# A change to a kernel

A Trainium2 kernel in raw Bass. Each change is traced through the code before it is run; then its result is given, and at the end why.

## The inputs

From the reference program:

~~~python
kernel_name = 'mk_xattn_ffn_d2_seqx_r4_78aa73'
~~~

The reference program's inputs, by name, type and shape:

~~~text
x: float32 [8, 512, 256]
ctx_512: float32 [8, 512, 128]
L0_xattn_Wq: float32 [256, 256]
L0_xattn_bq: float32 [256]
L0_xattn_Wk: float32 [128, 256]
L0_xattn_bk: float32 [256]
L0_xattn_Wv: float32 [128, 256]
L0_xattn_bv: float32 [256]
L0_xattn_Wo: float32 [256, 256]
L0_xattn_bo: float32 [256]
L0_ffn_router_w: float32 [256, 8]
L0_ffn_router_b: float32 [8]
L0_ffn_w1: float32 [8, 256, 1024]
L0_ffn_b1: float32 [8, 1024]
L0_ffn_w2: float32 [8, 1024, 256]
L0_ffn_b2: float32 [8, 256]
L1_xattn_Wq: float32 [256, 256]
L1_xattn_Wkv: float32 [512, 128]
L1_xattn_Wo: float32 [256, 256]
L1_ffn_w_gate: float32 [704, 256]
L1_ffn_w_up: float32 [704, 256]
L1_ffn_w_down: float32 [256, 704]
~~~

## The kernel

This version passes the check below. Parts that the changes do not touch are left out, as marked.

~~~python
from contextlib import ExitStack
import concourse.bass as bass
from concourse import mybir
F32 = mybir.dt.float32
F32R = mybir.dt.float32r
I32 = mybir.dt.int32
U32 = mybir.dt.uint32
ALU = mybir.AluOpType
ACT = mybir.ActivationFunctionType
AX_X = mybir.AxisListType.X
P = 128
B, S, D, C = 8, 512, 256, 128
NT = B * S // P
TB = S // P
H, DH = 16, 16
HG, G = 4, H // 4
KD = D // P
# ... lines 18 to 26 left out
class Chain:
    def __init__(self, eng, sem, count=0):
        self.eng, self.sem, self.count = eng, sem, count
    def then(self, ins):
        ins.then_inc(self.sem, 1)
        self.count += 1
        self.eng.wait_ge(self.sem, self.count)
# ... lines 34 to 87 left out
class AttentionWeights:
# ... lines 89 to 108 left out
            self.bq, self.bk = sb("bq", [P, KD]), sb("bk", [P, KD])
            self.bv, self.bo = sb("bv", [P, D]), sb("bo", [P, D])
            bq_in, bk_in, bv_in, bo_in = biases
            self.plain = [(self.bq[:, :], bq_in), (self.bk[:, :], bk_in),
                          (self.bv[:, :], bv_in.partition_broadcast(P)), (self.bo[:, :], bo_in.partition_broadcast(P))]
    def stage(self, ctx):
        self.raws = [ctx.enter_context(self.nc.sbuf_tensor(f"raw{i}_{self.tag}", list(hi.shape), F32))
                     for i, (_, hi, _) in enumerate(self.parts)]
        self.raw_load = [ctx.enter_context(self.nc.semaphore(f"raw_load{i}_{self.tag}"))
                         for i in range(len(self.parts))]
        self.plain_load = ctx.enter_context(self.nc.semaphore(f"plain_load_{self.tag}"))
        self.hi_ready = ctx.enter_context(self.nc.semaphore(f"hi_ready_{self.tag}"))
    def blank(self, eng):
        for base in (0, HALF_ROWS):
            eng.memset(self.ks[base + 32:base + 64, :, :].bitcast(F32), 1.0)
    def load(self, sp):
        for raw, done, (src, _, _) in zip(self.raws, self.raw_load, self.parts):
            sp.dma_start(raw[...], src).then_inc(done, 16)
        for dst, src in self.plain:
            sp.dma_start(dst, src).then_inc(self.plain_load, 16)
        if self.plain:
            sp.wait_ge(self.plain_load, 16 * len(self.plain))
    def split(self, dve):
        for i, (raw, done, (_, hi, lo)) in enumerate(zip(self.raws, self.raw_load, self.parts)):
            dve.wait_ge(done, 16)
            self.nc.vector.tensor_copy(hi, raw[...]).then_inc(self.hi_ready, 1)
            dve.wait_ge(self.hi_ready, i + 1)
            self.nc.vector.tensor_tensor(lo, raw[...], hi.bitcast(F32), ALU.subtract)
def first_stage(nc, x_sb, shift, rstd, x_in, x_load, ident_load, weights):
    with ExitStack() as ctx:
        stats = Stats(nc, ctx, "a0", x_sb, shift, rstd)
        weights.stage(ctx)
        with nc.Block() as block:
            @block.sync
            def _(sp):
                for b in range(B):
                    sp.dma_start(x_sb[:, b * TB:(b + 1) * TB, :],
                                 x_in[b].rearrange("(t p) d -> p t d", p=P)).then_inc(x_load[b], 16)
                dst, src, done = ident_load
                sp.dma_start(dst, src).then_inc(done, 16)
                weights.load(sp)
                sp.wait_ge(done, 16)
            @block.gpsimd
            def _(pool):
                weights.blank(nc.gpsimd)
            @block.vector
            def _(dve):
                for t in range(NT):
                    if t % TB == 0:
                        dve.wait_ge(x_load[t // TB], 16)
                    stats.of_tile(t)
                weights.split(dve)
                stats.finish(dve)
            @block.scalar
            def _(act):
                stats.root(act)
def maxima_of(g):
    return [(g, 2 * pl + half, t) for pl in range(HG // 2) for t in range(TB) for half in range(2)]
def plan_step_slots():
    maxima = [("MX", *args) for g in (2, 3) for args in maxima_of(g)]
    maxima += [("MX'", *args) for g in (0, 1) for args in maxima_of(g)]
    counts = [[2, 1, 1, 1, 1, 2, 1, 2], [2, 2, 3, 2, 2, 2, 2, 3], [2, 2, 3, 2, 2, 2, 2, 3], [2, 2, 2, 2, 2, 2, 2, 3]]
    others = {
        (0, 1): [("ZT'", 0)], (0, 2): [("ZT'", 1)], (0, 3): [("K'", 0)], (0, 4): [("K'", 1)],
        (0, 5): [("MT", 1)], (0, 6): [("OTprev", 3)], (0, 7): [("Q'", 0)],
        (1, 0): [("Q'", 1)], (1, 1): [("V'", 0)], (1, 2): [("V'", 1)], (1, 3): [("OZprev", 0)], (1, 4): [("OZprev", 1)],
        (1, 5): [("MT", 2)], (1, 6): [("OT", 0)],
        (2, 0): [("WOprev", 0)], (2, 1): [("WOprev", 1)], (2, 5): [("MT", 3)], (2, 6): [("OT", 1)],
        (3, 3): [("MT'", 0)], (3, 6): [("OT", 2)],
    }
    assert sum(map(sum, counts)) == len(maxima)
    plan = []
    for g in range(G):
        for u in range(UNITS):
# ... lines 183 to 189 stand in the diff
    def __init__(self, slots, after=None, first=False, last=False):
        self.slots, self.n, self.at = [], {"mx": 0, "act": 0, "dve": 0}, {}
        banks = list(after.banks) if after else [None] * SIDE_BANKS
        self.bank = after.bank if after else 0
        for key, tasks in slots:
            kept = []
            for name, *args in tasks:
                if first and name.endswith("prev") or last and name.endswith("'"):
                    continue
                name = name.replace("'", "").replace("prev", "")
                reader = READER[name]
                n = self.n[reader]
                kept.append((n, name, tuple(args), self.bank, banks.pop(0)))
                self.at[(name, *args)] = n
                self.n[reader] += 1
                banks.append((reader, n + 1))
                self.bank = (self.bank + 1) % SIDE_BANKS
            self.slots.append((key, kept))
        self.banks = [(reader, count - self.n[reader]) for reader, count in banks]
def plus(before, n, times=1):
    return {k: before[k] + n[k] * times for k in n}
def attention(nc, x_sb, ident, shift, rstd, ctxT, w, tag, background=()):
    wq_hi, wq_lo, wk_hi, wk_lo, wv_hi, wv_lo, wo_hi, wo_lo = \
        w.wq_hi, w.wq_lo, w.wk_hi, w.wk_lo, w.wv_hi, w.wv_lo, w.wo_hi, w.wo_lo
    bq, bk, bv, bo = w.bq, w.bk, w.bv, w.bo
    qs, ks = w.qs, w.ks
    with ExitStack() as ctx:
        def sb(name, shape, dt=F32):
            return ctx.enter_context(nc.sbuf_tensor(f"{name}_{tag}", shape, dt))
        def sem(name):
            return ctx.enter_context(nc.semaphore(f"{name}_{tag}"))
        q_hi, q_lo = sb("q_hi", [P, KD, S], F32R), sb("q_lo", [P, KD, S], F32R)
        k_hi, k_lo = sb("k_hi", [P, KD, S], F32R), sb("k_lo", [P, KD, S], F32R)
        z = sb("z", [P, TB, D])
        zT_hi, zT_lo = sb("zT_hi", [P, KD, S], F32R), sb("zT_lo", [P, KD, S], F32R)
        c_raw = sb("c_raw", [P, S])
        c_hi, c_lo = sb("c_hi", [P, S], F32R), sb("c_lo", [P, S], F32R)
        v_new = sb("v_new", [P, TB, D])
        v_ones = sb("v_ones", [P, TB, H, 32])
        probs = sb("probs", [P, TB, HG, S])
        turned = sb("turned", [P, KD, S])
        oT_sb = sb("oT_sb", [P, S])
        rsum = sb("rsum", [P, TB, HG])
        o = sb("o", [P, TB, D])
        oz_hi, oz_lo = sb("oz_hi", [P, KD, S], F32R), sb("oz_lo", [P, KD, S], F32R)
        mx = sb("mx", [P, G, HG * TB])
        mrow = sb("mrow", [HG * TB, P], F32R)
        rows = {name: nc.dram_tensor(f"rows{name}_{tag}", [B, PAIRS_OF_HEADS, 2, PARTS, S], F32).ap() for name in "QK"}
        s_bank = [ctx.enter_context(nc.psum_tensor(f"s_bank{i}_{tag}", [P, 2, S], F32)) for i in range(2)]
        o_bank = ctx.enter_context(nc.psum_tensor(f"o_bank_{tag}", [P, S], F32))
        side_bank = [ctx.enter_context(nc.psum_tensor(f"side_bank{i}_{tag}", [P, S], F32))
                     for i in range(SIDE_BANKS)]
        full = {r: sem(f"full_{r}") for r in ("mx", "act", "dve")}
        free = {r: sem(f"free_{r}") for r in ("mx", "act", "dve")}
        split_z = sem("split_z")
        split_oz = sem("split_oz")
        split_k = sem("split_k")
        split_q = sem("split_q")
        past_wait = sem("past_wait")
        s_full = sem("s_full")
        exp_done = sem("exp_done")
        pv_done = sem("pv_done")
        o_copied = sem("o_copied")
        z_ready = sem("z_ready")
        c_load = sem("c_load")
        hi_made = sem("hi_made")
        c_high = sem("c_high")
        c_ready = sem("c_ready")
        v_ready = sem("v_ready")
        bo_added = sem("bo_added")
        spread_out = {name: sem(f"spread_{name}") for name in "QK"}
        stacked = [sem(f"stacked{g}") for g in range(G)]
        m_landed = [sem(f"m_landed{g}") for g in range(G)]
        rsum_made = sem("rsum_made")
        pro = Tasks([(None, [("K", 0), ("K", 1), ("ZT", 0), ("ZT", 1), ("Q", 0), ("Q", 1), ("V", 0), ("V", 1)]
                      + [("MX", *args) for args in maxima_of(0)] + [("MT", 0)]
                      + [("MX", *args) for args in maxima_of(1)])])
        t_first = Tasks(plan_step_slots(), pro, first=True)
        t_loop = Tasks(plan_step_slots(), t_first)
        t_last = Tasks(plan_step_slots(), t_loop, last=True)
        epi = Tasks([(None, [("OT", 3), ("OZ", 0), ("OZ", 1), ("WO", 0), ("WO", 1)])], t_last)
        assert (t_loop.bank, t_loop.banks) == (t_first.bank, t_first.banks)
        before_loop = plus(pro.n, t_first.n)
        before_last = plus(before_loop, t_loop.n, B - 2)
        at_end = plus(before_last, t_last.n)
        def over_batches(eng, body):
            body(0, t_first, pro.n, True, False)
            with eng.Fori(0, B - 3) as i:
                body(i + 1, t_loop, {r: i * t_loop.n[r] + before_loop[r] for r in before_loop}, False, False)
            body(B - 2, t_loop, plus(before_loop, t_loop.n, B - 3), False, False)
            body(B - 1, t_last, before_last, False, True)
        def has_two_more(b):
            return not isinstance(b, int) or b + 2 < B
        block = ctx.enter_context(nc.Block())
        @block.sync
        def _(sp):
            def load_context(b):
                sp.dma_start(c_raw[:, :], ctxT[bass.ds(b, 1)].rearrange("a p s -> p (a s)")).then_inc(c_load, 16)
            def spread(b, name):
                parts = (q_hi, q_hi, q_lo) if name == "Q" else (k_hi, k_lo, k_hi)
                for part, src in enumerate(parts):
                    for m in range(KD):
                        dst = rows[name][bass.ds(b, 1), 4 * m:4 * m + 4, :, part * DH:(part + 1) * DH, :]
                        sp.dma_start(dst.rearrange("a q h d s -> (a q h) d s"),
                                     src[:, m, :].bitcast(F32)).then_inc(spread_out[name], 16)
            def stack(b, g):
                for name, dst in (("Q", qs), ("K", ks)):
                    for half in range(2):
                        src = rows[name][bass.ds(b, 1), 2 * g:2 * g + 2, half, :, :]
                        base = HALF_ROWS * half
                        sp.dma_start(dst[base:base + PARTS, 2 * g:2 * g + 2, :].bitcast(F32),
                                     src.rearrange("a q r s -> r (a q) s")).then_inc(stacked[g], 16)
            def max_row(n, g):
                sp.wait_ge(free["dve"], n + 1)
                for half in range(2):
                    row = HALF_ROWS * half + MROW
                    sp.dma_start(qs[row:row + 1, 2 * g:2 * g + 2, :].rearrange("a p (t q) -> a (p t) q", q=P)
                                 .bitcast(F32),
                                 mrow[8 * half:8 * half + 8, :].bitcast(F32)).then_inc(m_landed[g], 16)
            load_context(0)
            sp.wait_ge(split_k, 1)
            spread(0, "K")
            sp.wait_ge(split_q, 1)
            spread(0, "Q")
            for name in "KQ":
                sp.wait_ge(spread_out[name], SPREAD)
            for g in range(3):
                stack(0, g)
            max_row(pro.at[("MT", 0)], 0)
            sp.wait_ge(c_ready, 1)
            load_context(1)
            for dst, src, done in background:
                sp.dma_start(dst, src).then_inc(done, 16)
            def body(b, tasks, before, first, last):
                if has_two_more(b):
                    sp.wait_ge(c_ready, b + 2)
                    load_context(b + 2)
                if not first:
                    sp.wait_ge(s_full, b * 32)
                stack(b, 3)
                for (g, u), slot in tasks.slots:
                    for n, name, args, _, _ in slot:
                        if name == "MT":
                            max_row(before["dve"] + n, args[0])
                    if last:
                        continue
                    if (g, u) == (0, 5):
                        sp.wait_ge(split_k, b + 2)
                        spread(b + 1, "K")
                    if (g, u) == (1, 0):
                        sp.wait_ge(split_q, b + 2)
                        spread(b + 1, "Q")
                    if (g, u) in ((1, 5), (1, 7), (2, 7)):
                        free_group = {(1, 5): 0, (1, 7): 1, (2, 7): 2}[g, u]
                        sp.wait_ge(s_full, b * 32 + (free_group + 1) * UNITS)
                        if free_group == 0:
                            for name in "KQ":
                                sp.wait_ge(spread_out[name], b * SPREAD + 2 * SPREAD)
                        stack(b + 1, free_group)
            over_batches(sp, body)
# ... lines 350 to 368 stand in the diff
                pool.wait_ge(z_ready, b * TB + TB)
                xb = x_sb[:, bass.ds(b * TB, TB), :]
# ... lines 371 to 379 stand in the diff
                highs = 3 if first else b * 4 + 2
                if not first:
                    pool.wait_ge(pv_done, b * 16)
                pool.wait_ge(free["act"], before["act"])
                v4 = v_new[:, :, :].rearrange("p t (h d) -> p t h d", h=H)
                if not w.biased:
                    pool.sem_inc(past_wait, 1)
                    made = nc.gpsimd.tensor_copy(v_ones[:, :, :, 0:DH], v4)
                else:
# ... lines 389 to 406 stand in the diff
                act.wait_ge(full["act"], n + 1)
                i = args[0]
                if name == "V":
                    done = nc.scalar.activation(v_new[:, 2 * i:2 * i + 2, :],
                                                helper[:, :].rearrange("p (t n) -> p t n", t=2), ACT.Copy)
                elif name in ("ZT", "OZ"):
                    done = nc.scalar.activation(turned[:, i, :], helper[:, :], ACT.Copy)
                else:
                    dst, bias = (q_lo, bq) if name == "Q" else (k_lo, bk)
                    if not w.biased:
                        done = nc.scalar.activation(dst[:, i, :].bitcast(F32), helper[:, :], ACT.Copy)
                    else:
# ... lines 419 to 427 stand in the diff
                nc.scalar.activation(oT_sb[:, :], o_bank[:, :], ACT.Copy).then_inc(o_copied, 1)
            def normalise(b, t):
                nt = b * TB + t
# ... lines 431 to 444 stand in the diff
                for (g, u), slot in tasks.slots:
                    kt, pl = divmod(u, 2)
                    act.wait_ge(s_full, b * 32 + (g * UNITS + u + 1))
                    if pl == 0 and not (first and g == 0):
                        act.wait_ge(pv_done, b * 16 + (4 * g + kt - 3))
                    nc.scalar.activation(probs[:, kt, 2 * pl:2 * pl + 2, :], s_bank[u % 2][:, :, :], ACT.Exp,
                                         scale=SCALE).then_inc(exp_done, 1)
                    if u == 3 and not (first and g == 0):
                        turned_before = 0 if g == 0 else tasks.at.get(("OT", (g - 2) % G), -1) + 1
                        copy_group(b, g, before["dve"] + turned_before)
                    for n, name, args, bank, _ in slot:
# ... lines 456 to 463 stand in the diff
                if args[0] != 0:
                    return
                if name == "Q":
                    act.wait_ge(spread_out["Q"], b * SPREAD + SPREAD)
                elif name == "K":
                    act.wait_ge(spread_out["K"], b * SPREAD + SPREAD)
                elif name == "ZT" and not first:
                    act.wait_ge(split_z, b + 1)
                elif name == "OZ":
                    act.wait_ge(split_z, (B if last else b + 2))
                elif name == "V":
                    act.wait_ge(v_ready, b + 1)
            over_batches(act, body)
            copy_group(B, 0, at_end["dve"])
            for _, slot in epi.slots:
                for n, name, args, bank, _ in slot:
                    if READER[name] == "act":
                        if args[0] == 0:
                            act.wait_ge(split_oz, B - 1)
# ... lines 483 to 493 stand in the diff
                at = (h % 2) * 2 * TB + (h // 2) * TB + t
                nc.vector.tensor_reduce(mx[:, g, at:at + 1], side_bank[bank][:, :], AX_X,
                                        ALU.max).then_inc(free["mx"], 1)
            def read(n, name, args, helper, b, groups):
                dve.wait_ge(full["dve"], n + 1)
                if name == "MT":
                    if groups is not None:
                        dve.wait_ge(m_landed[(args[0] - 1) % G], groups * 2)
                    done = nc.vector.tensor_scalar(mrow[:, :], helper[0:HG * TB, 0:P], -1.0, None, ALU.mult)
                elif name == "OT":
                    g = args[0]
                    hv = helper[:, :].rearrange("p (t h e) -> p t h e", t=TB, h=HG)
                    dve.wait_ge(free["dve"], n)
                    nc.vector.reciprocal(rsum[:, :, :], hv[:, :, :, DH]).then_inc(rsum_made, 1)
                    dve.wait_ge(rsum_made, groups + 1)
                    done = nc.vector.tensor_tensor(
                        o[:, :, g * 64:(g + 1) * 64].rearrange("p t (h d) -> p t h d", h=HG), hv[:, :, :, 0:DH],
                        rsum[:, :, :].unsqueeze(3).broadcast_to([P, TB, HG, DH]), ALU.mult)
                else:
                    if w.biased:
                        dve.wait_ge(bo_added, b + 1)
                    xt = x_sb[:, bass.ds(b * TB + 2 * args[0], 2), :]
                    done = nc.vector.tensor_tensor(xt, helper[:, :].rearrange("p (t n) -> p t n", t=2), xt, ALU.add)
                done.then_inc(free["dve"], 1)
            for _, slot in pro.slots:
                for n, name, args, bank, _ in slot:
                    if name == "MX":
# ... lines 521 to 528 stand in the diff
                        if name == "MX":
                            maximum(before["mx"] + n, bank, args)
                        elif name == "MT":
# ... lines 532 to 544 stand in the diff
        def _(pe):
            def three(out, hi_w, lo_w, hi_x, lo_x, start, stop):
                nc.tensor.matmul(out, hi_w, hi_x, start=start, stop=False)
                nc.tensor.matmul(out, hi_w, lo_x, start=False, stop=False)
                return nc.tensor.matmul(out, lo_w, hi_x, start=False, stop=stop)
            def bank_free(prior, before):
                if prior is not None:
                    reader, count = prior
                    pe.wait_ge(free[reader], before[reader] + count)
            def score_rows(args, bank, b):
                g, h, t = args
                if h == 0 and t == 0:
                    pe.wait_ge(stacked[g], b * 64 + 64)
                rows_of = slice(HALF_ROWS * (h % 2), HALF_ROWS * (h % 2) + PARTS)
                pair = 2 * g + h // 2
                nc.tensor.matmul(side_bank[bank][:, :], qs[rows_of, pair, t * P:(t + 1) * P], ks[rows_of, pair, :],
                                 start=True, stop=True).then_inc(full["mx"], 1)
            def fill(name, args, a, b, groups, due):
                i = args[0]
                if name == "ZT":
                    if i == 0:
                        pe.wait_ge(z_ready, b * TB + TB)
                    for t in range(TB):
                        done = nc.tensor.transpose(a[:, t * P:(t + 1) * P], z[:, t, i * P:(i + 1) * P], ident)
                elif name == "Q":
                    if i == 0:
                        pe.wait_ge(split_z, b + 1)
                    ms = slice(i * P, (i + 1) * P)
                    for k in range(KD):
                        done = three(a[:, :], wq_hi[:, k, ms], wq_lo[:, k, ms], zT_hi[:, k, :], zT_lo[:, k, :],
                                     k == 0, k == KD - 1)
                elif name == "K":
                    if i == 0:
                        pe.wait_ge(c_ready, b + 1)
                    ms = slice(i * P, (i + 1) * P)
                    done = three(a[:, :], wk_hi[:, ms], wk_lo[:, ms], c_hi[:, :], c_lo[:, :], True, True)
                elif name == "V":
                    for j in range(2):
                        ts = slice((2 * i + j) * P, (2 * i + j + 1) * P)
                        done = three(a[:, j * D:(j + 1) * D], c_hi[:, ts], c_lo[:, ts], wv_hi[:, :], wv_lo[:, :],
                                     True, True)
                elif name == "MT":
                    pe.wait_ge(free["mx"], due)
                    done = nc.tensor.transpose(a[0:HG * TB, 0:P], mx[:, i, :], ident)
                elif name == "OT":
                    pe.wait_ge(o_copied, groups + 1)
                    for t in range(TB):
                        done = nc.tensor.transpose(a[:, t * P:(t + 1) * P], oT_sb[:, t * P:(t + 1) * P], ident)
                elif name == "OZ":
                    if i == 0:
                        pe.wait_ge(free["dve"], due)
                    for t in range(TB):
                        done = nc.tensor.transpose(a[:, t * P:(t + 1) * P], o[:, t, i * P:(i + 1) * P], ident)
                else:
                    if i == 0:
                        pe.wait_ge(split_oz, b + 1)
                    for j in range(2):
                        ts = slice((2 * i + j) * P, (2 * i + j + 1) * P)
                        for k in range(KD):
                            done = three(a[:, j * D:(j + 1) * D], oz_hi[:, k, ts], oz_lo[:, k, ts], wo_hi[:, k, :],
                                         wo_lo[:, k, :], k == 0, k == KD - 1)
                done.then_inc(full[READER[name]], 1)
            def quad(g, kt):
                for h in range(HG):
                    done = nc.tensor.matmul(o_bank[32 * h:32 * h + 32, :], v_ones[:, kt, HG * g + h, :],
                                            probs[:, kt, h, :], start=kt == 0, stop=kt == TB - 1)
                done.then_inc(pv_done, 1)
            none_before = {"mx": 0, "act": 0, "dve": 0}
            seen = 0
            for _, slot in pro.slots:
                for _, name, args, bank, prior in slot:
                    bank_free(prior, none_before)
                    if name == "MX":
                        score_rows(args, bank, 0)
                        seen += 1
                    else:
                        fill(name, args, side_bank[bank], 0, 0, seen)
            def body(b, tasks, before, first, last):
                def side(tasks_here, g):
                    for _, name, args, bank, prior in tasks_here:
                        whose = b - 1 if name in ("OZ", "WO") else b if name == "OT" or args[0] >= 2 else b + 1
                        bank_free(prior, before)
                        if name == "MX":
                            score_rows(args, bank, whose)
                        else:
                            due = None
                            if name == "MT":
                                due = before["mx"] + (args[0] - 1) % G * HG * TB
                            elif name == "OZ":
                                due = before["dve"] + (tasks.at["OT", G - 1] + 1)
                            whose = b + 1 if name in ("ZT", "K", "Q", "V") else whose
                            fill(name, args, side_bank[bank], whose, b * 4 + (g - 1), due)
                for (g, u), slot in tasks.slots:
# ... lines 638 to 661 left out
                    if u in (1, 3) and not (first and g == 0):
                        if u == 1:
                            pe.wait_ge(exp_done, b * 32 + g * UNITS)
                        quad((g - 1) % G, 2 + (u - 1) // 2)
                    side(slot[late:], g)
            over_batches(pe, body)
            pe.wait_ge(exp_done, B * 32)
            for kt in (2, 3):
                quad(G - 1, kt)
            for _, slot in epi.slots:
                for _, name, args, bank, prior in slot:
                    bank_free(prior, at_end)
                    fill(name, args, side_bank[bank], B - 1, B * 4 - 1, at_end["dve"] + (epi.at["OT", G - 1] + 1))
I = 704
# ... lines 676 to 702 left out
def fp4_weight_shapes():
    return [(f"{name}_{part}", shape) for name, shape in (("wg", [P, KD, I]), ("wu", [P, KD, I]), ("wd", [P, IK, D]))
            for part in ("hi", "lo")]
def fp4_weights(nc, ident, w_in, kept, beside):
    with ExitStack() as ctx:
# ... lines 708 to 720 left out
        turned = sem("turned")
        hi_made = sem("hi_made")
# ... lines 723 to 725 left out
        for m, (hi, lo) in enumerate((wg, wu)):
            for k in range(KD):
                for j0 in (0, 4):
                    js = range(j0, min(j0 + 4, IK))
                    n = min(I, (js[-1] + 1) * P) - j0 * P
                    groups.append((m, [raw[m][:, j, k * P:(k + 1) * P] for j in js],
                                   hi[:, k, j0 * P:j0 * P + n], lo[:, k, j0 * P:j0 * P + n], n))
# ... lines 733 to 741 left out
        with nc.Block() as block:
            @block.sync
            def _(sp):
                for i in range(2):
                    whole = I // P
                    sp.dma_start(raw[i][:, 0:whole, :],
                                 w_in[i][0:whole * P, :].rearrange("(t p) d -> p t d", p=P)).then_inc(load[i], 16)
                    sp.dma_start(raw[i][0:I - whole * P, whole, :], w_in[i][whole * P:I, :]).then_inc(load[i], 16)
# ... lines 750 to 759 left out
            def _(dve):
# ... lines 761 to 765 left out
                for i, r in enumerate(raw):
# ... lines 767 to 771 left out
                    dve.sem_inc(quantized, 1)
                for n, (_, _, hi, lo, width) in enumerate(groups):
                    dve.wait_ge(hi_made, n + 1)
                    nc.vector.tensor_tensor(lo, shaped(banks[n % 2], width, lo), hi.bitcast(F32),
                                            ALU.subtract).then_inc(lo_made, 1)
            @block.tensor
            def _(pe):
                for n, (m, sources, _, _, _) in enumerate(groups):
# ... lines 780 to 784 left out
                    last.then_inc(turned, 1)
            @block.scalar
            def _(act):
                for n, (_, _, hi, _, width) in enumerate(groups):
                    act.wait_ge(turned, n + 1)
                    nc.scalar.activation(hi, shaped(banks[n % 2], width, hi), ACT.Copy).then_inc(hi_made, 1)
PAIR = 2
PAIRS = NT // PAIR
def fp4_network(nc, x_sb, ident, shift, rstd, weights, w_load, out):
    with ExitStack() as ctx:
# ... lines 795 to 802 left out
        zT_hi = [sb(f"zT_hi{r}", [P, KD, PAIR * P], F32R) for r in range(2)]
        zT_lo = [sb(f"zT_lo{r}", [P, KD, PAIR * P], F32R) for r in range(2)]
# ... lines 805 to 822 left out
        zT_lo_ready = sem("zT_lo")
# ... lines 824 to 843 left out
        def over_turns(eng, stages):
            low, high = -max(a for _, a in stages), PAIRS - min(a for _, a in stages)
            begin = 2 - min(min(a for _, a in stages), 0) + 1
            begin += begin % 2
            count = (PAIRS - max(a for _, a in stages) - begin) // 2
# ... lines 849 to 852 left out
            for u in range(low, begin):
                turn(u, u % 2)
            with eng.Fori(0, count) as j:
                turn(j * 2 + begin, 0)
                turn(j * 2 + (begin + 1), 1)
            for u in range(begin + 2 * count, high):
# ... lines 859 to 868 left out
        def _(pool):
# ... lines 870 to 875 left out
            def low_z(u, r):
                pool.wait_ge(zT_read, u * 2 + 2)
                nc.gpsimd.tensor_tensor(zT_lo[r][:, :, :], zT_raw[r][:, :, :], zT_hi[r][:, :, :].bitcast(F32),
                                        ALU.subtract).then_inc(zT_lo_ready, 1)
# ... lines 880 to 904 left out
            over_turns(pool, [(scale_z, 3), (round_h(0), 0), (round_h(1), 0), (scale_h(0), 0), (scale_h(1), 0),
                              (low_z, 3), (low_h(0), 0), (low_h(1), 0)])
        @block.scalar
        def _(act):
# ... lines 909 to 915 left out
            def high_z(u, r):
# ... lines 917 to 920 left out
                nc.scalar.activation(zT_hi[r][:, :, :], src, ACT.Copy).then_inc(zT_read, 1)
                nc.scalar.activation(zT_raw[r][:, :, :], src, ACT.Copy).then_inc(zT_read, 1)
# ... lines 923 to 928 left out
            def high_h(s):
                def of_tile(u, r):
# ... lines 931 to 935 left out
                    nc.scalar.activation(hT_hi[s][:, :, :], src, ACT.Copy).then_inc(hT_read, 1)
                    nc.scalar.activation(hT_raw[s][:, :, :], src, ACT.Copy).then_inc(hT_read, 1)
# ... lines 938 to 983 left out
        def _(pe):
# ... lines 985 to 988 left out
            def turn_z(u, r):
                pe.wait_ge(zq_ready, u + 1)
                reached(pe, zT_read, u * 2)
                for k in range(KD):
                    for s in range(PAIR):
                        at = (k * PAIR + s) * P
                        last = nc.tensor.transpose(zT_bank[:, 0, at:at + P], zq[:, s, k * P:(k + 1) * P], ident)
                last.then_inc(zT_full, 1)
            def first(s):
                def of_tile(u, r):
# ... lines 999 to 1002 left out
                    for bank_, (hi, lo) in ((gate_bank, wg), (up_bank, wu)):
                        for c in range(2):
                            cs = slice(c * HALF, (c + 1) * HALF)
                            for k in range(KD):
                                last = three(bank_[:, c, 0:HALF], zT_hi[r][:, k, ts], zT_lo[r][:, k, ts], hi[:, k, cs],
                                             lo[:, k, cs], k == 0, k == KD - 1)
# ... lines 1009 to 1033 left out
E, TOPK, HX = 8, 2, 1024
SLOT_TOKENS = 256
ST = SLOT_TOKENS // P
SLOT_TILES = (B * S * TOPK - E) // SLOT_TOKENS + E
# ... lines 1038 to 1043 left out
def moe_route(nc, x_sb, ident, shift, rstd, route_in, filler_done, z_rows, slot, gates, tile_expert,
              fp4_in, fp4_kept):
    router_w, router_b, before_in, expert_in, tile_in = route_in
    with ExitStack() as ctx:
# ... lines 1048 to 1052 left out
        before = sb("before", [P, P])
# ... lines 1054 to 1080 left out
        turned = sem("turned")
# ... lines 1082 to 1090 left out
        with nc.Block() as block:
            @block.sync
            def _(sp):
                sp.dma_start(rw[:, :, :], router_w.rearrange("(k p) e -> p k e", p=P)).then_inc(load, 16)
                sp.dma_start(rb[:, :], router_b.partition_broadcast(P)).then_inc(load, 16)
                sp.dma_start(before[:, :], before_in).then_inc(load, 16)
# ... lines 1097 to 1102 left out
            def _(dve):
# ... lines 1104 to 1124 left out
                dve.sem_inc(chosen_ready, 1)
# ... lines 1126 to 1128 left out
                chain.count += 1
                chain.then(v.tensor_copy(scan[0][:, :, :], count_bank[:, :, :]))
                step, at, n = 1, 0, TOPK * NT
                while step < n:
                    v.tensor_copy(scan[1 - at][:, 0:step, :], scan[at][:, 0:step, :]).then_inc(chain_sem, 1)
                    chain.count += 1
                    chain.then(v.tensor_tensor(scan[1 - at][:, step:n, :], scan[at][:, step:n, :],
                                               scan[at][:, 0:n - step, :], ALU.add))
                    step, at = 2 * step, 1 - at
                chain.then(v.tensor_scalar(tiles[:, :], scan[at][:, n - 1, :], 1.0 / SLOT_TOKENS,
# ... lines 1139 to 1143 left out
                while step < E:
                    v.tensor_copy(ends[1 - to][:, 0:step], ends[to][:, 0:step]).then_inc(chain_sem, 1)
                    chain.count += 1
# ... lines 1147 to 1151 left out
                chain.then(v.tensor_tensor(place[:, :, :], scan[at][:, :, :], counts[:, :, :], ALU.subtract))
# ... lines 1153 to 1170 left out
            def _(act):
                for j in range(NT // 2):
                    act.wait_ge(turned, j + 1)
                    reached(act, scored, j - 1)
                    nc.scalar.activation(zT[:, j % 2, :, :, :], zT_bank[j % 2][:, :, :, :],
                                         ACT.Copy).then_inc(zT_ready, 1)
# ... lines 1177 to 1179 left out
            def _(pe):
                def turn(j):
# ... lines 1182 to 1187 left out
                    last.then_inc(turned, 1)
# ... lines 1189 to 1202 left out
                nc.tensor.matmul(rank_bank[:, :, :].rearrange("p c e -> p (c e)"), before[:, :], columns,
# ... lines 1204 to 1213 left out
def moe_experts(nc, ident, tile_expert, weights, z_rows, y_rows):
    w1_in, b1_in, w2_in, b2_in = weights
    with ExitStack() as ctx:
# ... lines 1217 to 1227 left out
        zT_hi, zT_lo = ring("zT_hi", [P, KD, SLOT_TOKENS], F32R), ring("zT_lo", [P, KD, SLOT_TOKENS], F32R)
# ... lines 1229 to 1339 left out
        def _(act):
            def high_w(i, half, r, s):
# ... lines 1342 to 1344 left out
                elif s == PIECES:
                    act.wait_ge(w2_load[r], (half + 1) * 16)
                    reached(act, h_used, (i - 1) * HC)
                nc.scalar.activation(pieces(w1_hi[r], w2_hi[r], s), pieces(w1_raw[r], w2_raw[r], s),
                                     ACT.Copy).then_inc(w1_high if s < PIECES else w2_high, 1)
            def high_z(i, r):
                act.wait_ge(z_turned, i + 1)
                nc.scalar.activation(zT_hi[r][:, :, :], zT_bank[:, :, :], ACT.Copy).then_inc(z_high, 1)
# ... lines 1353 to 1371 left out
        def _(dve):
# ... lines 1373 to 1383 left out
            def low_z(i, r):
                dve.wait_ge(z_high, i + 1)
                nc.vector.tensor_tensor(zT_lo[r][:, :, :], zT_bank[:, :, :], zT_hi[r][:, :, :].bitcast(F32),
                                        ALU.subtract).then_inc(z_split, 1)
# ... lines 1388 to 1393 left out
            def body(i, half, r, first, last):
                for c in range(HC):
# ... lines 1396 to 1401 left out
                    if not last and c == 2:
                        low_z(i + 1, 1 - r)
# ... lines 1404 to 1410 left out
            low_z(0, 0)
# ... lines 1412 to 1414 left out
        def _(pe):
# ... lines 1416 to 1426 left out
            def first_product(i, r, c):
# ... lines 1428 to 1434 left out
                for k in range(KD):
                    last = three(h_bank_of(c), w1_hi[r][:, k, cs], w1_lo[r][:, k, cs], zT_hi[r][:, k, :],
                                 zT_lo[r][:, k, :], k == 0, k == KD - 1)
# ... lines 1438 to 1449 left out
            def body(i, half, r, first, last):
                for c in range(HC):
# ... lines 1452 to 1456 left out
                    elif not first:
# ... lines 1458 to 1500 left out
def cross_attention_blocks(nc, x_in, context_t, wq0, bq0, wk0, bk0, wv0, bv0, wo0, bo0, router_w, router_b,
                           w1, b1, w2, b2, wq1, wk1, wv1, wo1, w_gate, w_up, w_down, identity, before, expert,
# ... lines 1503 to 1506 left out
    with ExitStack() as ctx:
# ... lines 1508 to 1514 left out
        x_load = [ctx.enter_context(nc.semaphore(f"x_load{b}")) for b in range(B)]
        ident = ident_sb[:, :]
        fills = -(-SLOTS // (B * S))
        with nc.semaphore("layer0_first") as first:
# ... lines 1519 to 1521 left out
        for i in range(fills):
            n = min(B * S, SLOTS - i * B * S)
            fill.append((z_rows[i * B * S:i * B * S + n, :], x_rows[0:n, :], filler))
# ... lines 1525 to 1529 left out
        with ExitStack() as layer:
# ... lines 1531 to 1533 left out
            moe_route(nc, x_sb, ident, shift, rstd, (router_w, router_b, before, expert, slot_tile),
# ... lines 1535 to 1551 left out
def kernel(**inputs):
# ... lines 1553 to 1558 left out
    laid_out = {
# ... lines 1560 to 1571 left out
        "before": _np.triu(_np.ones((P, P), _np.float32), 1),
# ... lines 1573 to 1576 left out
    arrays, args = {}, []
    for name, value in laid_out.items():
        value = _np.ascontiguousarray(value)
        arrays[f"{name}_dram"] = value
        args.append(nc.dram_tensor(f"{name}_dram", value.shape, _mybir.dt.from_np(value.dtype),
                                   kind="ExternalInput").ap())
    args.append(nc.dram_tensor("out_dram", (B, S, D), _mybir.dt.from_np(_np.dtype("float32")),
# ... lines 1584 to 1587 left out
~~~

## The check

Each version is built for the chip and then run in the instruction-level simulator with its race detector on. The run must end, and the outputs must be finite and agree with the reference within bounds. A version can fail by a data race, a semaphore race, a deadlock, NaN or inf, wrong values, a read of memory that it has not written, or a refusal by the build. The simulator fills memory that was never written with NaN and refuses most reads of bytes that still belong to an earlier tile. The race detector takes semaphore waits and drains, with what follows from them, as order. Queue order serves between TensorE's matmuls and transposes, except in the row-tile case below; on another engine it does not order a compute instruction's write after an earlier compute instruction's read, whatever the distance. It also counts as data races, when nothing orders them, two engines on one PSUM bank and 32-partition quadrant, reads included; two matmuls from different row tiles of one tiling mode into one bank and quadrant; and two Pool instructions in which different Q7 cores both read or both write the same 16 partitions, the cores being counted from each operand's start partition. A wait on an engine's compute instruction covers its earlier compute instructions. Most reads of SBUF or PSUM bytes last written under another tensor's name are refused, padding included.

## Change 1, to the kernel above

~~~diff
--- before.py
+++ after.py
@@ -183,7 +183,6 @@
             m = [maxima.pop(0) for _ in range(counts[g][u])]
             plan.append(((g, u), m[:2] + others.get((g, u), []) + m[2:]))
     return plan
-HIGH_SLOTS = {(0, 2): "ZT", (0, 5): "K", (1, 1): "Q", (1, 5): "OZ"}
 READER = {"MX": "mx", "ZT": "act", "Q": "act", "K": "act", "V": "act", "OZ": "act", "MT": "dve", "OT": "dve",
           "WO": "dve"}
 class Tasks:
@@ -350,19 +349,25 @@
         @block.gpsimd
         def _(pool):
             nc.gpsimd.memset(v_ones[:, :, :, DH:32], 1.0)
-            def low(count, lo, whole, hi, done):
+            def low(count, lo, whole, hi, read, done):
+                pool.wait_ge(free["act"], read)
+                pool.sem_inc(past_wait, 1)
+                nc.gpsimd.tensor_copy(hi[:, :, :], whole).then_inc(hi_made, 1)
                 pool.wait_ge(hi_made, count + 1)
                 nc.gpsimd.tensor_tensor(lo[:, :, :], whole, hi[:, :, :].bitcast(F32), ALU.subtract).then_inc(done, 1)
             def low_context(b):
+                pool.wait_ge(c_load, b * 16 + 16)
+                pool.sem_inc(past_wait, 1)
+                nc.gpsimd.tensor_copy(c_hi[:, :], c_raw[:, :]).then_inc(c_high, 1)
                 pool.wait_ge(c_high, b + 1)
                 nc.gpsimd.tensor_tensor(c_lo[:, :], c_raw[:, :], c_hi[:, :].bitcast(F32),
                                         ALU.subtract).then_inc(c_ready, 1)
-            def low_z(count):
-                low(count, zT_lo, turned[:, :, :], zT_hi, split_z)
-            def low_projection(count, hi, lo, done):
-                low(count, lo, lo[:, :, :].bitcast(F32), hi, done)
-            def low_output(count):
-                low(count, oz_lo, turned[:, :, :], oz_hi, split_oz)
+            def low_z(count, read):
+                low(count, zT_lo, turned[:, :, :], zT_hi, read, split_z)
+            def low_projection(count, hi, lo, read, done):
+                low(count, lo, lo[:, :, :].bitcast(F32), hi, read, done)
+            def low_output(count, read):
+                low(count, oz_lo, turned[:, :, :], oz_hi, read, split_oz)
             def add_output_bias(b):
                 if not w.biased:
                     return
@@ -371,9 +376,9 @@
                 nc.gpsimd.tensor_tensor(xb, xb, bo[:, :].unsqueeze(1).broadcast_to([P, TB, D]),
                                         ALU.add).then_inc(bo_added, 1)
             low_context(0)
-            low_projection(0, k_hi, k_lo, split_k)
-            low_z(1)
-            low_projection(2, q_hi, q_lo, split_q)
+            low_projection(0, k_hi, k_lo, pro.at["K", 1] + 1, split_k)
+            low_z(1, pro.at["ZT", 1] + 1)
+            low_projection(2, q_hi, q_lo, pro.at["Q", 1] + 1, split_q)
             low_context(1)
             add_output_bias(0)
             def body(b, tasks, before, first, last):
@@ -389,18 +394,20 @@
                     bv4 = bv[:, :].rearrange("p (h d) -> p h d", h=H).unsqueeze(1).broadcast_to([P, TB, H, DH])
                     made = nc.gpsimd.tensor_tensor(v_ones[:, :, :, 0:DH], v4, bv4, ALU.add)
                 made.then_inc(v_ready, 1)
+                def read(name):
+                    return before["act"] + (tasks.at[name, 1] + 1)
                 if not last:
-                    low_z(highs)
-                    low_projection(highs + 1, k_hi, k_lo, split_k)
-                    low_projection(highs + 2, q_hi, q_lo, split_q)
+                    low_z(highs, read("ZT"))
+                    low_projection(highs + 1, k_hi, k_lo, read("K"), split_k)
+                    low_projection(highs + 2, q_hi, q_lo, read("Q"), split_q)
                 if not first:
-                    low_output(highs + (0 if last else 3))
+                    low_output(highs + (0 if last else 3), read("OZ"))
                 if not last:
                     add_output_bias(b + 1)
                 if has_two_more(b):
                     low_context(b + 2)
             over_batches(pool, body)
-            low_output((B - 1) * 4 + 3)
+            low_output((B - 1) * 4 + 3, at_end["act"] + (epi.at["OZ", 1] + 1))
         @block.scalar
         def _(act):
             def read(n, name, args, helper):
@@ -419,9 +426,6 @@
                         done = nc.scalar.activation(dst[:, i, :].bitcast(F32), helper[:, :], ACT.Identity,
                                                     bias=bias[:, i:i + 1])
                 done.then_inc(free["act"], 1)
-            def high_context(b):
-                act.wait_ge(c_load, b * 16 + 16)
-                nc.scalar.activation(c_hi[:, :], c_raw[:, :], ACT.Copy).then_inc(c_high, 1)
             def copy_group(b, g, turned_before):
                 act.wait_ge(pv_done, b * 16 + 4 * g)
                 act.wait_ge(full["dve"], turned_before)
@@ -431,14 +435,12 @@
                 nc.scalar.activation(z[:, t, :], x_sb[:, bass.ds(nt, 1), :].rearrange("p a d -> p (a d)"),
                                      ACT.Identity, bias=shift[:, bass.ds(nt, 1)],
                                      scale=rstd[:, bass.ds(nt, 1)]).then_inc(z_ready, 1)
-            high_context(0)
             for t in range(TB):
                 normalise(0, t)
             for _, slot in pro.slots:
                 for n, name, args, bank, _ in slot:
                     if READER[name] == "act":
                         read(n, name, args, side_bank[bank])
-            high_context(1)
             for t in range(TB):
                 normalise(1, t)
             def body(b, tasks, before, first, last):
@@ -456,8 +458,6 @@
                         if READER[name] == "act":
                             wait(b, name, args, first, last)
                             read(before["act"] + n, name, args, side_bank[bank])
-                    if (g, u) == (G - 1, 2) and has_two_more(b):
-                        high_context(b + 2)
                     if g == G - 2 and u >= UNITS - TB and has_two_more(b):
                         normalise(b + 2, u - (UNITS - TB))
             def wait(b, name, args, first, last):
@@ -483,11 +483,6 @@
                         read(at_end["act"] + n, name, args, side_bank[bank])
         @block.vector
         def _(dve):
-            def high(name, n):
-                dve.wait_ge(free["act"], n + 1)
-                hi, whole = {"ZT": (zT_hi, turned), "OZ": (oz_hi, turned), "Q": (q_hi, q_lo), "K": (k_hi, k_lo)}[name]
-                whole = whole[:, :, :] if name in ("ZT", "OZ") else whole[:, :, :].bitcast(F32)
-                nc.vector.tensor_copy(hi[:, :, :], whole).then_inc(hi_made, 1)
             def maximum(n, bank, args):
                 g, h, t = args
                 dve.wait_ge(full["mx"], n + 1)
@@ -521,8 +516,6 @@
                         maximum(n, bank, args)
                     elif READER[name] == "dve":
                         read(n, name, args, side_bank[bank], 0, None)
-                    elif args[0] == 1 and name != "V":
-                        high(name, n)
             def body(b, tasks, before, first, last):
                 for (g, u), slot in tasks.slots:
                     for n, name, args, bank, _ in slot:
@@ -532,13 +525,9 @@
                             read(before["dve"] + n, name, args, side_bank[bank], 0, b * 16 + 16)
                         elif READER[name] == "dve":
                             read(before["dve"] + n, name, args, side_bank[bank], b - 1, b * 4 + (g - 1))
-                    if (g, u) in HIGH_SLOTS and (HIGH_SLOTS[g, u], 1) in tasks.at:
-                        high(HIGH_SLOTS[g, u], before["act"] + tasks.at[(HIGH_SLOTS[g, u], 1)])
             over_batches(dve, body)
             for _, slot in epi.slots:
                 for n, name, args, bank, _ in slot:
-                    if (name, args) == ("OZ", (1,)):
-                        high(name, at_end["act"] + n)
                     if READER[name] == "dve":
                         read(at_end["dve"] + n, name, args, side_bank[bank], B - 1, B * 4 - 1)
         @block.tensor
~~~

### Trace

1. Hunks in order.
- `HIGH_SLOTS` is removed; it was the DVE schedule for the hi copies.
- `low` on Pool gains a `free["act"]` wait, a `past_wait` increment and the hi copy, which increments `hi_made`. Buffers: zT, q, k, oz hi/lo and `turned`.
- `low_context` gains a `c_load` wait, a `past_wait` increment and the copy `c_raw` → `c_hi`, which increments `c_high`.
- `low_z`, `low_projection` and `low_output` pass a `read` count in the prologue, body and epilogue.
- `high_context` and its three ACT call sites go: before the prologue, after it, and at slot (3,2).
- DVE's `high` and its three call sites go.

2. Operands. `nc.gpsimd.tensor_copy(hi[:, :, :], whole)` is SBUF to SBUF. The Trainium skill's page on the GPSIMD engine lists `tensor_copy` among its operations and bars only PSUM; `turned`, `q_lo`, `k_lo`, `c_raw` and the hi buffers are all `sb(...)`. The output stays F32R, as on DVE and ACT before. No buffer grows, so no space sum is needed.

3. `hi_made` counts. The prologue uses 0, 1, 2, giving 3. Body 0 has `highs = 3`, so 3, 4, 5, giving 6. Body 1 has `1*4+2 = 6`, so 6, 7, 8 and 9 for the output, giving 10; body 2 starts at 10. Body 6 uses 26 to 29. Body 7 starts at 30 and does only `low_output(30)`; the epilogue uses `7*4+3 = 31`. Each wait `count + 1` is met only by the copy just before it on Pool, and no value is skipped. `past_wait` has increments from Pool only in the printed lines, and no printed wait uses it.

4. Do the `free["act"]` thresholds name the right reads? In `pro` the act tasks are K0, K1, ZT0, ZT1, Q0, Q1, V0, V1, numbered 0 to 7. The waits are 2, 4, 6. In `t_first` the `prev` tasks are dropped, leaving the act tasks ZT0, ZT1, K0, K1, Q0, Q1, V0, V1; with `before["act"] = 8` the waits are 10, 12, 14, and V1 completes at 16. In `t_loop` OZ0, OZ1 follow V1, so `read("OZ")` is 10 past `before`. The epilogue waits for OZ1. All of them name the last write of `turned`, `q_lo` or `k_lo` before the copy.

5. Who still reads the old `zT_hi`, `q_hi`, `k_hi` or `oz_hi`? For q and k, ACT runs `act.wait_ge(spread_out["Q"], b * SPREAD + SPREAD)` (and the K form) before its task 0, so a `free["act"]` past it covers the old DMA reads. For `zT_hi`, the new ZT fill follows the old Q matmuls on PE, and ACT reads that fill before incrementing `free`. The same argument with OZ after the earlier WO covers `oz_hi`. TensorE matmuls complete in program order by the skill's TensorE page, so these close.

6. Can Pool now hang the ring? Pool at body b waits for ZT, K, Q and OZ of slots (0,2) to (1,4). PE's K fill waits `c_ready >= b + 2` for batch b+1, which comes from `low_context(b + 1)` at the end of body b-1 (or in the prologue for batch 1). ACT's V read waits `v_ready >= b + 1`, signalled at the top of Pool's body. No cycle appears among these.

7. Removed order around `c_hi` and `c_lo`. The old copy for batch b+2 ran on ACT at slot (3,2), behind ACT's V reads of slots (1,1) and (1,2) with their `act.wait_ge(full["act"], n + 1)`. The old Pool subtraction waited on `c_high` from that copy, so `c_lo` was ordered too. Now the only wait before `nc.gpsimd.tensor_copy(c_hi[:, :], c_raw[:, :])` is `pool.wait_ge(c_load, b * 16 + 16)`, plus whatever Pool waited for earlier. Does that cover PE's V matmuls, which read `c_hi[:, ts]` and `c_lo[:, ts]`?

8. Prologue, `low_context(1)`: Pool has waited for `free["act"] >= 6`, not for V0 and V1 of batch 0. It also needs `c_load >= 32`. SP issues `load_context(1)` after `max_row(pro.at[("MT", 0)], 0)`, which waits `free["dve"]` for MT 0. MT 0 is after V0 and V1 in PE's order, and DVE read it after `full["dve"]`. The chain V → MT → `free["dve"]` → load → `c_load` → Pool closes this one.

9. Middle body, b = 1 to 5: `low_output(..., read("OZ"))` comes before `low_context(b + 2)`. OZ1 follows V1 of batch b+1 on PE and in ACT's reads, so that wait covers V. Bodies 6 and 7 have no `low_context`.

10. Body 0: `first` is true, so `if not first: low_output(...)` is skipped. Pool's last relevant wait is `free["act"] >= 14`, Q1 of batch 1. `add_output_bias(1)` returns, or waits `z_ready >= 8`, which ACT's `normalise(1, t)` supplies before the loop. Then `low_context(2)` waits `c_load >= 48`. SP issues that load first in its body 0: `sp.wait_ge(c_ready, b + 2)` with b = 0, then `load_context(b + 2)`. `c_ready >= 2` comes from prologue `low_context(1)`. None of this follows V of batch 1.

11. PE meets V of batch 1 in `t_first` slots (1,1) and (1,2), after Q1 at (1,0): `three(a[...], c_hi[:, ts], c_lo[:, ts], wv_hi..., wv_lo...)`. Its done reaches `free["act"]` only as 15 and 16; Pool asked for 14. Could Pool's intervening hi and lo work order it? Their `hi_made` waits are on Pool's own copies. So Pool's write of `c_hi` for batch 2, and then `c_lo`, has no order after PE's reads of batch 1. Pool's Q work may delay it in time, but a delay is not order.

12. Remaining places: `c_raw` is reloaded only after `c_ready`, which follows both Pool reads. In-place `k_lo` subtraction waits `hi_made` from the copy that read `k_lo`. `turned` is reused under `split_z`, as ACT's printed waits show. These stand.

13. Weighing: every later batch is covered by the OZ wait, and the prologue by MT 0, but body 0 has neither. The forecast is a data race on `c_hi` (then `c_lo`) between Pool's copy for batch 2 and PE's V matmuls for batch 1. It is present on every schedule as a missing order, and wrong values would be only a possible consequence.

Verdict before the run: it fails with a data race (chance of passing: 6 in 100).

### Result

The version failed with a data race.

~~~text
RaceCondition: Single-core race (core 0)
WRITE(c_hi_l0) without proper synchronization with prior op READ(c_hi_l0) which is PE instruction #143, but this WRITE is only synchronized with PE instructions through #137.
Prior Instruction I-2458 :  PE Matmult out=[dt.float32@side_bank0_l0_set:[[512, 128], [1, 256]]] in=[dt.float32r@wv_lo_l0_set:[[256, 128], [1, 256]], dt.float32r@c_hi_l0_set:[[512, 128], [1, 128]]] start_tensor_calc=False stop_tensor_calc=False tile_size=(128, 128) tile_position=(0, 0) 
Current Instruction I-572 :  PL TensorCopy out=[dt.float32r@c_hi_l0_set:[[512, 128], [1, 512]]] in=[dt.float32@c_raw_l0_set:[[512, 128], [1, 512]]]  update:S[c_high_l0]++1
~~~

## Trying a fix

Steps 10, 11 and 13 found it: in body 0 the Pool copy I-572 overwrites `c_hi_l0` while ordered only through PE #137, so the V matmul #143 is uncovered. The repair makes Pool wait for batch 1's V1 read, count 16, before `low_context(2)`.

~~~diff
--- before.py
+++ after.py
@@ -406,4 +406,5 @@
                     add_output_bias(b + 1)
                 if has_two_more(b):
+                    pool.wait_ge(free["act"], read("V"))
                     low_context(b + 2)
             over_batches(pool, body)
~~~

In body 0 `read("V")` is 8 + 7 + 1 = 16, which ACT reaches only after both V fills, so both context buffers are free. In later bodies the OZ wait is already higher. The new risk is a deadlock, but V needs only `c_ready` of its own batch and `v_ready` from the top of Pool's body, both given earlier. A second fault hidden behind the first, perhaps at `turned`, is the larger doubt. Chance of passing: 88 in 100.

The patched version passed the check.

The run confirms that the V wait closes the race, and shows no second fault; it was not run on a chip. It cures the fault, and also waits for ACT's read where PE's matmuls would do. In later bodies it adds nothing beyond the OZ wait. The forecast's "V needs only" is too narrow: PE's earlier Q fill needs `split_z`, which Pool gives before the new wait.

## Why change 1 failed

The deciding rule is the check's: waits, with what follows from them, give order between engines; likely timing does not. Before the change ACT ran `high_context(b + 2)` at slot (3,2), after its own V reads had waited on `full["act"]`. The Trainium skill's architecture overview says the engines run in parallel and unsynchronised access is a real hazard, so a chip could get wrong V values.

The trace in hindsight. Steps 10 and 11 decided it, and the runs bear them out.

Step 12 is false in "`turned` is reused under `split_z`, as ACT's printed waits show". That holds for OZ after ZT. For ZT after a previous body's OZ, `split_z >= b + 1` is already met before that body's `low_output`. The order comes from `pe.wait_ge(split_oz, b + 1)` before WO, then PE order and ACT's `full["act"]` wait. The last body has no ZT, so its OZ follows the previous body's OZ and rests on that same chain. The reuse is still ordered.

The `hi_made` counts and the act thresholds recompute as stated. The patched version adds no V wait to the prologue and passed, which agrees with step 8's chain through MT 0.

To carry over. When a copy that overwrites a matmul operand moves to another engine, find which wait on the new engine covers the last matmul reading the old contents, and test it on the first trip, where a conditional stage that carried the order may be skipped.
